# A change to a kernel

A Trainium2 kernel in raw Bass. Each change is traced through the code before it is run; then its result is given, and at the end why.

## The inputs

From the reference program:

~~~python
kernel_name = 'mk_decoder_preln_d1_seqx_r4_a85ea0'
~~~

The reference program's inputs, by name, type and shape:

~~~text
x: float32 [16, 128, 256]
ctx_1024: float32 [16, 128, 256]
L0_attn_Wq: float32 [256, 1024]
L0_attn_Wk: float32 [256, 1024]
L0_attn_Wv: float32 [256, 1024]
L0_attn_Wr: float32 [1024, 256]
L0_xattn_w_q: float32 [256, 1024]
L0_xattn_w_k: float32 [256, 1024]
L0_xattn_w_v: float32 [256, 1024]
L0_xattn_w_o: float32 [1024, 256]
L0_ffn_w_in: float32 [1024, 256]
L0_ffn_w_out: float32 [256, 512]
L0_ffn_w1: float32 [1024, 256]
L0_ffn_w2: float32 [8, 256, 512]
L0_ffn_wg: float32 [2, 256]
L0_ffn_we: float32 [8, 256]
L0_ffn_gb: float32 [2]
L0_ffn_eb: float32 [8]
~~~

## The kernel

This version passes the check below. Parts that the changes do not touch are left out, as marked.

~~~python
import itertools
from contextlib import ExitStack
import concourse.bass as bass
from concourse import mybir
F32 = mybir.dt.float32
F32R = mybir.dt.float32r
ACT = mybir.ActivationFunctionType
ALU = mybir.AluOpType
AX = mybir.AxisListType
P = 128
B, S, D = 16, 128, 256
HEADS, HD = 16, 64
INNER = HEADS * HD
HID = 512
GROUPS, PER_GROUP = 2, 4
NE = GROUPS * PER_GROUP
NG = GROUPS + NE
TOP_K = 2
# ... lines 19 to 22 left out
TPG = 4
GT = TPG * P
NGRP = B // TPG
KT = D // P
PAIRS = HEADS // 2
HT = HID // P
CHUNK = KT * INNER
WARM = 13
STAGES = 3
CHOICES = TOP_K
# ... lines 33 to 42 stand in the diff
        def sem(name):
            return ctx.enter_context(nc.semaphore(name))
        def sb(name, shape, dt=F32, stack=ctx):
            return stack.enter_context(nc.sbuf_tensor(name, shape, dt))
        def ps(name):
            return ctx.enter_context(nc.psum_tensor(name, [P, 2, 512], F32))
        xres = sb("xres", [P, B, D])
        stage = sb("stage", [P, STAGES, CHUNK])
# ... lines 51 to 55 left out
        bnst = sb("bnst", [P, TPG, 6])
        mv = sb("mv", [P, TPG, 2])
        veps = sb("veps", [P, TPG])
        rstd = sb("rstd", [P, TPG])
        mhalf = sb("mhalf", [P, TPG])
        eps = sb("eps", [P, TPG])
        psS, psW, psT, psA = ps("psS"), ps("psW"), ps("psT"), ps("psA")
        x_first = [sem(f"x_first{t}") for t in range(TPG)]
# ... lines 64 to 70 stand in the diff
        bn_done, bn_seen, mv_done, eps_done, rstd_done, z_done = (
            sem("bn_done"), sem("bn_seen"), sem("mv_done"), sem("eps_done"), sem("rstd_done"), sem("z_done"))
        rstd_seen, z_centred = sem("rstd_seen"), sem("z_centred")
        zT_mm, z_hi, z_lo = sem("zT_mm"), sem("z_hi"), sem("z_lo")
        qk_mm, q_copied, k_copied = sem("qk_mm"), sem("q_copied"), sem("k_copied")
        v_mm, v_copied = sem("v_mm"), sem("v_copied")
        s_masked = sem("s_masked")
        s_mm, min_done, exp_done, recip_done, prob_done = (
            sem("s_mm"), sem("min_done"), sem("exp_done"), sem("recip_done"), sem("prob_done"))
        pT_mm, pT0_copied, pT1_copied = sem("pT_mm"), sem("pT0_copied"), sem("pT1_copied")
        oT_mm, oT_hi, oT_lo = sem("oT_mm"), sem("oT_hi"), sem("oT_lo")
        proj_mm, res_done = sem("proj_mm"), sem("res_done")
        gate_mm, gate_biased, gate_T, gate_copied, gate_step, gate_exp = (
            sem("gate_mm"), sem("gate_biased"), sem("gate_T"), sem("gate_copied"), sem("gate_step"), sem("gate_exp"))
# ... lines 85 to 103 stand in the diff
        def rows(g):
            return xres[:, bass.ds(g * TPG, TPG), :]
        def row_tile(g, t):
            return flat(xres[:, bass.ds(g * TPG + t, 1), :])
# ... lines 108 to 125 left out
        def ln_rows(dve, g, row_g):
# ... lines 127 to 129 left out
            for t in range(TPG):
                nc.vector.tensor_scalar(z[:, t, :], row_tile(row_g, t), mv[:, t, 0:1], rstd[:, t:t + 1],
                                        ALU.subtract, ALU.mult).then_inc(z_done, 1)
        def ln_scale(pool, g):
            pool.wait_ge(mv_done, (g + 1) * TPG)
            nc.gpsimd.tensor_tensor(veps[:], mv[:, :, 1], eps[:], ALU.add).then_inc(eps_done, 1)
            pool.wait_ge(eps_done, g + 1)
            nc.gpsimd.tensor_tensor(rstd[:], veps[:], mhalf[:], ALU.pow).then_inc(rstd_done, 1)
        def ln_rows_pool(pool, g, row_g, tiles, elsewhere=1):
# ... lines 139 to 145 left out
            pool.wait_ge(z_centred, (g - elsewhere) * TPG + tiles[-1] + 1)
            for t in tiles:
                nc.gpsimd.tensor_tensor(z[:, t, :], z[:, t, :], rstd[:, t:t + 1].broadcast_to([P, D]),
                                        ALU.mult).then_inc(z_done, 1)
# ... lines 150 to 153 left out
        def z_transposes(pe, g, halves):
            pe.wait_ge(z_done, (g + 1) * TPG)
            for k, bank in halves:
                for t in range(TPG):
                    mm = nc.tensor.transpose(bank[:, t * P:(t + 1) * P], z[:, t, k * P:(k + 1) * P], ident[:])
                mm.then_inc(zT_mm, 1)
        def first_z_transposes(pe, halves):
            for t in range(TPG):
                pe.wait_ge(z_done, t + 1)
                for k, bank in halves:
                    mm = nc.tensor.transpose(bank[:, t * P:(t + 1) * P], z[:, t, k * P:(k + 1) * P], ident[:])
# ... lines 165 to 186 left out
        def gate_logits(pe, n, z_g, bank):
            pe.wait_ge(z_lo, (n + L0 + 1) * KT)
            for k in range(KT):
                mm = product(psW[0:NG, bank, :], (gws[0][:, k, :], gws[1][:, k, :]), (z_g[0][:, k, :], z_g[1][:, k, :]),
# ... lines 191 to 217 left out
        def wait_lo(eng, name):
            before = PIECES[:PIECES.index(name) + 1]
            by_pool = sum(n in BY_POOL for n in before)
            if name in BY_POOL:
                eng.wait_ge(w_lo_pool, by_pool)
            else:
                eng.wait_ge(w_lo, len(before) - by_pool)
        def piece(n, shape):
            return stage[:, n % STAGES, 0:shape[1] * shape[2]].rearrange("p (a b) -> p a b", a=shape[1])
        def load(sp, n, src):
            if n >= STAGES:
                wait_lo(sp, PIECES[n - STAGES])
            sp.dma_start(piece(n, src.shape), src).then_inc(stage_in[n % STAGES], 16)
        def weights_hi(act, n, dst, scale=1.0):
            act.wait_ge(stage_in[n % STAGES], 16 * (n // STAGES + 1))
            nc.scalar.activation(dst, piece(n, dst.shape), ACT.Copy, scale=scale).then_inc(w_hi, 1)
        def weights_lo(dve, n, dst, hi, scale=1.0):
            dve.wait_ge(w_hi, n + 1)
            nc.vector.scalar_tensor_tensor(dst, piece(n, dst.shape), scale, hi.bitcast(F32),
                                           ALU.mult, ALU.subtract).then_inc(w_lo, 1)
        def weights_lo_pool(pool, n, dst, hi):
            pool.wait_ge(w_hi, n + 1)
            nc.gpsimd.tensor_tensor(dst, piece(n, dst.shape), hi.bitcast(F32), ALU.subtract).then_inc(w_lo_pool, 1)
        def hi_lo(name, shape, stack=ctx):
            return sb(f"{name}_hi", shape, F32R, stack), sb(f"{name}_lo", shape, F32R, stack)
# ... lines 243 to 262 stand in the diff
        with att:
            def ab(name, shape, dt=F32):
                return sb(name, shape, dt, att)
            wh = [wq_hi, wk_hi, ab("wv_hi", [P, KT, INNER], F32R)]
# ... lines 267 to 269 left out
            craw = stage[:, 2, CHUNK // 2:].rearrange("p (k t) -> p k t", k=KT)
# ... lines 271 to 282 left out
            Q, K, V = 0, 1, 2
# ... lines 284 to 317 left out
            def _(sp):
                xv_ = x.rearrange("(g t p) d -> g p t d", p=P, t=TPG)
                for t in range(0, TPG, 2):
                    sp.dma_start(xres[:, t, :], xv_[0][:, t, :]).then_inc(x_first[t], 16)
                for n in range(STAGES):
                    load(sp, n, pieces[n][0])
                ctx_v = ctxT.rearrange("(k p) t -> p k t", p=P)
                sp.dma_start(graw[:], k_rows(wgate)).then_inc(gate_in, 16)
                sp.dma_start(gbias[:], bgate).then_inc(gate_in, 16)
                for n in range(STAGES, 2 * STAGES):
                    load(sp, n, pieces[n][0])
                for g in range(1, NGRP):
                    sp.dma_start(xres[:, g * TPG:(g + 1) * TPG, :], xv_[g]).then_inc(x_in[g - 1], 16)
# ... lines 331 to 338 stand in the diff
                    load(sp, n, pieces[n][0])
                for g in range(1, NGRP):
                    sp.wait_ge(c_lo, g)
                    sp.dma_start(craw, ctx_v[:, :, g * GT:(g + 1) * GT]).then_inc(ctx_in, 16)
                sp.wait_ge(c_lo, NGRP)
                for n in range(N_ATT, len(pieces)):
                    load(sp, n, pieces[n][0])
                load(sp, len(pieces), late_sources[0])
                sp.wait_ge(slots_zero, 16)
            @block.gpsimd
# ... lines 349 to 355 stand in the diff
                nc.gpsimd.affine_select(out=ident[:], in_=ident[:], compare_op=ALU.not_equal, fill=1.0, base=0,
                                        pattern=[[-1, P]], channel_multiplier=1).then_inc(consts, 1)
                nc.gpsimd.affine_select(out=mask[:], in_=mask[:], compare_op=ALU.is_ge, fill=-MASK, base=0,
                                        pattern=[[-1, P]], channel_multiplier=1).then_inc(consts, 1)
                pool.wait_ge(consts, N_CONST)
                def normalise(p, i, h):
                    pool.wait_ge(recip_done, 2 * (p + i) + h + 1)
                    r = slice(h * TPG, (h + 1) * TPG)
                    nc.gpsimd.tensor_tensor(prob[i][:, r, :], prob[i][:, r, :],
                                            rsum[i][:, r].unsqueeze(2).broadcast_to([P, TPG, P]),
                                            ALU.mult).then_inc(prob_done, 1)
                def duo(G, d, after):
# ... lines 368 to 379 left out
                    if d == LN_AT:
                        ln_scale(pool, G + 1)
                        ln_rows_pool(pool, G + 1, row_g, range(TPG))
                    for n, by_pool in swaps(G, d):
# ... lines 384 to 389 stand in the diff
                    for d in range(PEEL, DUOS):
                        duo(G, d, 0)
                    for d in range(PEEL):
                        duo(G + 1, d, 0)
# ... lines 394 to 403 left out
                nc.gpsimd.memset(earlier[:], 1.0).then_inc(ffn_ones, 1)
                nc.gpsimd.memset(before[:].bitcast(F32), 1.0).then_inc(ffn_ones, 1)
                nc.gpsimd.memset(ones[:].bitcast(F32), 1.0).then_inc(ffn_ones, 1)
# ... lines 407 to 409 left out
                pool.wait_ge(ffn_ones, 3)
                nc.gpsimd.affine_select(out=earlier[:], in_=earlier[:], compare_op=ALU.is_gt, fill=0.0, base=0,
                                        pattern=[[1, NE], [-1, NE]], channel_multiplier=0).then_inc(ffn_consts, 1)
                nc.gpsimd.affine_select(out=before[:], in_=before[:].bitcast(F32), compare_op=ALU.is_gt, fill=0.0,
                                        base=0, pattern=[[1, P]], channel_multiplier=-1).then_inc(ffn_consts, 1)
                nc.gpsimd.iota(thresholds[:], pattern=[[P, B]], base=0, channel_multiplier=0,
                               allow_small_or_imprecise_dtypes=True).then_inc(ffn_consts, 1)
                nc.gpsimd.iota(slot_ids[:], pattern=[[1, NT]], base=0, channel_multiplier=0,
                               allow_small_or_imprecise_dtypes=True).then_inc(ffn_consts, 1)
            @block.scalar
            def _(act):
                xv_ = x.rearrange("(g t p) d -> g p t d", p=P, t=TPG)
                for t in range(1, TPG, 2):
                    act.dma_start(xres[:, t, :], xv_[0][:, t, :]).then_inc(x_first[t], 16)
# ... lines 424 to 431 left out
                def pT_copy(p, i):
                    act.wait_ge(pT_mm, 2 * (p + i) + 1)
                    nc.scalar.activation(flat(pT[i][:, 0, :, :]), psT[:, 0, :], ACT.Copy).then_inc(pT0_copied, 1)
# ... lines 435 to 447 left out
                def duo(G, d, after, depth=2):
                    D = G * DUOS + d
# ... lines 450 to 484 left out
                    else:
# ... lines 486 to 496 left out
                            next_weights()
                            q_copy(p + 2, 1)
                        else:
                            z_split_hi(act, L0, Z_IN_T, z_of[ORDER[0]][0])
                            exps(p, 0, range(4, 8))
                            exps(p, 1, range(0, 8))
                            act.wait_ge(slots_zero, 16)
                            gate_bias(act, 0, above, 0)
                            oT_split(STEPS - 4, 0, psW[:, 1, :])
                            oT_split(STEPS - 4, 1, psW[:, 0, :])
                    if isinstance(G, int) and (G, d) == GATE_AT:
                        act.wait_ge(gate_in, 32)
                        nc.scalar.activation(gws[0][:], graw[:], ACT.Copy).then_inc(g_hi, 1)
# ... lines 510 to 545 left out
            def _(dve):
# ... lines 547 to 549 left out
                def pT_copy(p, i):
                    dve.wait_ge(pT_mm, 2 * (p + i) + 2)
                    nc.vector.tensor_copy(flat(pT[i][:, 1, :, :]), psT[:, 1, :]).then_inc(pT1_copied, 1)
# ... lines 553 to 570 left out
                def duo(G, d, after, causal=True, depth=2, sub=0):
                    D = G * DUOS + d
# ... lines 573 to 697 left out
            def _(pe):
# ... lines 699 to 701 left out
                def q_or_k(sub, n, jj, c_ready, z_ready, bank=None):
# ... lines 703 to 707 left out
                    for i, k in enumerate((1, 0)):
# ... lines 709 to 711 left out
                        mm = product(psW[:, n, :] if bank is None else bank, (wh[n][:, k, c], wl[n][:, k, c]), (hi[:, k, :], lo[:, k, :]),
                                     i == 0, i == KT - 1)
                    mm.then_inc(qk_mm, 1)
                def v_project(sub, half, t, bank):
# ... lines 716 to 718 left out
                    for k in range(KT):
                        mm = product(bank, (hi[:, k, r], lo[:, k, r]), (wh[V][:, k, c], wl[V][:, k, c]),
                                     k == 0, k == KT - 1)
                    mm.then_inc(v_mm, 1)
                def scores(p, i, free=True, ahead=lambda: None):
# ... lines 724 to 727 left out
                    for b in range(TPG):
# ... lines 729 to 731 left out
                        for h, r in enumerate(head_rows):
                            mm = nc.tensor.matmul(psX[i][:, h, c], q[i][r, c], kt[i][r, c], start=True, stop=True,
# ... lines 734 to 736 left out
                def p_transposes(i):
                    for n in range(2 * TPG):
                        c = slice(n * HD, (n + 1) * HD)
                        for half, r in enumerate(head_rows):
                            mm = nc.tensor.transpose(psT[:, half, c], prob[i][r, n, :], ident[r, r])
                            if n == 2 * TPG - 1:
                                mm.then_inc(pT_mm, 1)
                def weighted_values(p, i, j, bank, ahead=lambda: None):
                    pe.wait_ge(pT0_copied, p + i + 1)
                    pe.wait_ge(pT1_copied, p + i + 1)
                    for b in range(TPG):
# ... lines 748 to 750 left out
                        for h, r in enumerate(head_rows):
                            c = slice(j * P + h * HD, j * P + (h + 1) * HD)
                            mm = nc.tensor.matmul(bank[r, keys].rearrange("p (a q) -> p a q", a=2), v[:, b, c],
                                                  pT[i][:, :, h * TPG + b, :], start=True, stop=True, skip_group_check=True)
                    mm.then_inc(oT_mm, 1)
                def out_project(j, n, bank):
                    for t in (2 * n, 2 * n + 1):
                        for i in range(2):
                            mm = product(bank[:, (t % 2) * D:(t % 2 + 1) * D], (oT[i][0][:, t, :], oT[i][1][:, t, :]),
# ... lines 760 to 762 left out
                def duo(sub, G, d, after, depth=2):
# ... lines 764 to 794 left out
                    def projections(i, new, freed):
                        for n in range(2):
                            last = new and (i, n) == (1, K)
# ... lines 798 to 902 left out
        with ffn:
            def fb(name, shape, dt=F32):
                return sb(name, shape, dt, ffn)
            wouts = hi_lo("wout", [P, HT, D], ffn)
            w2s = hi_lo("w2", [P, HT, NE * D], ffn)
# ... lines 908 to 912 left out
            probs = fb("probs", [P, B, NG])
# ... lines 914 to 920 left out
            rank = fb("rank", [P, B, NE])
            wse = fb("wse", [P, B, NE])
            sel = fb("sel", [P, B, NE], F32R)
            unsel = fb("unsel", [P, B, NE])
            tiles_of = fb("tiles_of", [P, NE])
            base = fb("base", [P, NE])
            ends = fb("ends", [P, NE])
            pos = mask[:].rearrange("p (t e) -> p t e", e=NE)
# ... lines 929 to 953 stand in the diff
            Y_BANKS = [psT[:, 1, 0:D], psS[:, 0, 0:D], psS[:, 1, 0:D]]
            def hT(n, i):
                b = i % BUFS
                return w1s[n][:, b // 2, (b % 2) * HID:(b % 2 + 1) * HID].rearrange("p (k t) -> p k t", k=HT)
# ... lines 958 to 966 stand in the diff
            W2_PARTS = [(k, slice(c * INNER, (c + 1) * INNER)) for k in range(HT) for c in range(2)]
            ROUND = (range(0, B),)
            UNITS = [f"H{T}" for T in H_ORDER] + [f"S{g}{m}" for g in S_ORDER for m in range(HT)]
            BEHIND = UNITS.index("S03")
            S_UNITS = [n for n in UNITS if n[0] == "S"]
            def s_before(u):
                return sum(n[0] == "S" for n in UNITS[:u])
            block2 = ffn.enter_context(nc.Block())
            @block2.sync
            def _(sp):
                sp.wait_ge(w2_copied, 16)
                for k in range(HT):
                    sp.dma_start(w2s[1][:, k, :].bitcast(F32), w2_raw[k]).then_inc(w2_in[k], 16)
                sp.wait_ge(scattered, B * CHOICES * 16)
# ... lines 981 to 1000 stand in the diff
                pool.wait_ge(z_done, (L0 + 4) * TPG)
                weights_lo_pool(pool, N_ATT + 2, wq_lo[:], wq_hi[:])
# ... lines 1003 to 1023 stand in the diff
                    act.wait_ge(ab_mm, u + 1)
                    if u >= 2:
                        if UNITS[u - 2][0] == "S":
                            act.wait_ge(h_lo, s_before(u - 1))
                        else:
                            act.wait_ge(h_done, u - 1)
                    nc.scalar.activation(silu[:, u % 2, :], ABS[u % 2][:, 0, :], ACT.Silu).then_inc(silu_done, 1)
                def split(name):
# ... lines 1032 to 1038 stand in the diff
                    act.wait_ge(w2_in[k], 16)
                    nc.scalar.activation(w2s[0][:, k, c], w2s[1][:, k, c].bitcast(F32), ACT.Copy).then_inc(w2_hi, 1)
                def exps(r):
                    tiles = slice(ROUND[r][0], ROUND[r][-1] + 1)
                    act.wait_ge(gate_step, r * GSTEPS + 4)
                    nc.scalar.activation(flat(probs[:, tiles, :]), flat(logits[:, tiles, :]), ACT.Exp).then_inc(gate_exp, 1)
# ... lines 1045 to 1072 left out
                def expert_hi(i):
                    act.wait_ge(hT_mm, i + 1)
                    if i >= BUFS:
                        act.wait_ge(y_mm, i - BUFS + 1)
# ... lines 1077 to 1084 stand in the diff
                unit(BEHIND - 1)
                split(UNITS[BEHIND - 1])
                for i in range(NT):
                    if i + 2 < NT:
# ... lines 1089 to 1096 left out
            def _(dve):
                def chain(signal, before):
                    count = [before]
                    def link(ins):
                        count[0] += 1
                        ins.then_inc(signal, 1)
                    def linked():
                        dve.wait_ge(signal, count[0])
                    return link, linked
                def wide(ap, n):
                    return ap.unsqueeze(len(ap.shape)).broadcast_to([*ap.shape, n])
                def of_round(r):
                    tiles = slice(ROUND[r][0], ROUND[r][-1] + 1)
                    by_group = [t[:, tiles, GROUPS:NG].rearrange("p t (g e) -> p t g e", g=GROUPS) for t in (logits, probs)]
                    return tiles, logits[:, tiles, 0:GROUPS], by_group[0], probs[:, tiles, 0:GROUPS], by_group[1]
                def gate_maxima(r):
                    tiles, lg, le, _, _ = of_round(r)
                    link, linked = chain(gate_step, r * GSTEPS)
# ... lines 1115 to 1119 left out
                def gate_ranks(r, between=None):
                    tiles, _, _, pg, pe4 = of_round(r)
# ... lines 1122 to 1126 left out
                    link, linked = chain(gate_step, r * GSTEPS + 4)
# ... lines 1128 to 1161 left out
                    nc.vector.scalar_tensor_tensor(sel[:, tiles].rearrange("p t (g e) -> p t g e", g=GROUPS),
                                                   rank[:, tiles].rearrange("p t (g e) -> p t g e", g=GROUPS), TOP_K - 0.5,
                                                   wide(picked_, PER_GROUP), ALU.is_lt, ALU.mult).then_inc(sel_done, 1)
                def unselected():
                    dve.wait_ge(sel_done, 1)
                    nc.vector.tensor_scalar(unsel[:], sel[:].bitcast(F32), -BIG, BIG, ALU.mult,
                                            ALU.add).then_inc(unsel_done, 1)
                    nc.vector.tensor_tensor(wse[:], wse[:], sel[:].bitcast(F32), ALU.mult).then_inc(unsel_done, 1)
                def logits_copy(r):
                    dve.wait_ge(gate_T, NGRP)
                    first, behind = ROUND[r][0], ROUND[r][-1] + 1
                    nc.vector.tensor_copy(flat(logits[:, first:behind, :]),
                                          psW[:, 1, first * NG:behind * NG]).then_inc(gate_copied, 1)
                def unit(u):
                    name = UNITS[u]
                    dve.wait_ge(silu_done, u + 1)
                    if name[0] == "H":
                        T = int(name[1:])
                        if u >= HSLOTS + 2:
# ... lines 1181 to 1189 stand in the diff
                def split(name):
                    u, m = UNITS.index(name), int(name[2])
                    dve.wait_ge(h_hi, S_UNITS.index(name) + 1)
                    nc.vector.tensor_tensor(hids[1][:, m, :], silu[:, u % 2, :], hids[0][:, m, :].bitcast(F32),
                                            ALU.subtract).then_inc(h_lo, 1)
                def w2_lo_part(i):
                    k, c = W2_PARTS[i]
# ... lines 1197 to 1202 stand in the diff
                    dve.wait_ge(unsel_done, 2)
                    total = slots_ps[:, B, :]
                    link(nc.vector.tensor_tensor(full, wide(total, B), thresholds[:].unsqueeze(1).broadcast_to([P, NE, B]),
                                                 ALU.is_gt))
                    linked()
                    link(nc.vector.tensor_reduce(tiles_of[:], full, AX.X, ALU.add))
                    linked()
# ... lines 1210 to 1217 left out
                    linked()
                    link(nc.vector.tensor_tensor(low, pos, unsel[:], ALU.add))
                    link(nc.vector.tensor_tensor(high, pos, unsel[:], ALU.subtract))
                    linked()
                    link(nc.vector.tensor_reduce(chosen_pos[:, 0, :], low, AX.X, ALU.min))
                    link(nc.vector.tensor_reduce(chosen_pos[:, 1, :], high, AX.X, ALU.max))
                    linked()
# ... lines 1225 to 1238 stand in the diff
                        link(nc.vector.tensor_tensor(match, pos, wide(chosen_pos[:, c, :], NE), ALU.is_equal))
                    linked()
                    for match in (match1, match2):
                        link(nc.vector.tensor_tensor(match, match, wse[:], ALU.mult))
                    linked()
                    for c, match in enumerate((match1, match2)):
# ... lines 1245 to 1266 stand in the diff
                    dve.wait_ge(res_done, added_before(STEPS // 2 + 1) + bank + 1)
                    for t in (2 * bank, 2 * bank + 1):
                        ln_tile(L0 + 3, 3, t)
                ln_joined(dve, L0 + 3)
# ... lines 1271 to 1275 left out
                unit(2)
                logits_copy(0)
                dve.wait_ge(gate_copied, 1)
                dve.wait_ge(ffn_consts, 4)
# ... lines 1280 to 1285 stand in the diff
                slot_experts()
                unit(6)
# ... lines 1288 to 1293 stand in the diff
                        w2_lo_part(u - 9)
                unit(UNITS.index("S30"))
                def expert_lo(i):
                    dve.wait_ge(hT_hi, i + 1)
                    nc.vector.tensor_tensor(flat(hT(1, i)), T_BANKS[i % BUFS], flat(hT(0, i)).bitcast(F32),
                                            ALU.subtract).then_inc(hT_lo, 1)
                for u in range(UNITS.index("S30") + 1, BEHIND - 1):
                    unit(u)
                    if UNITS[u] == "S01":
                        add_shared(3)
                    split(UNITS[u - 1])
                    if UNITS[u - 1] == "S33":
# ... lines 1306 to 1336 stand in the diff
                    u = UNITS.index(name)
                    pair = ABS[u % 2]
                    if u >= 2:
                        pe.wait_ge(h_done, u - 1)
                    if u >= BEHIND:
                        pe.wait_ge(y_copied, NT - 2 if u == BEHIND else NT)
                    if name[0] == "H":
                        T = int(name[1:])
                        for half in range(2):
                            if half and between is not None:
                                between()
                            for k in range(KT):
                                mm = token_half(pair, zs[T // TPG], T % TPG, half, k)
                    else:
# ... lines 1351 to 1353 left out
                        for half in range(2):
# ... lines 1355 to 1357 left out
                            for k in range(KT):
                                mm = product(pair[:, half, :], (wins[0][:, k, c], wins[1][:, k, c]),
                                             (zs[g][0][:, k, :], zs[g][1][:, k, :]), k == 0, k == KT - 1)
                    mm.then_inc(ab_mm, 1)
                def shared_out(g):
                    n = S_ORDER.index(g)
                    wait_lo(pe, "wout")
                    if n:
                        pe.wait_ge(shared_added, 2 * n)
                    for k in range(HT):
                        pe.wait_ge(h_lo, n * HT + k + 1)
                        for t in range(TPG):
                            r = slice(t * P, (t + 1) * P)
# ... lines 1371 to 1377 stand in the diff
                    nc.tensor.matmul(slots_ps[:, 0:B, :], before[:], sel[:], start=True, stop=False, skip_group_check=True)
                    for t in range(B):
                        mm = nc.tensor.matmul(slots_ps[:, t + 1:B + 1, :], ones[:],
                                              sel[:, t, :].unsqueeze(1).broadcast_to([P, B - t, NE]), start=False,
                                              stop=t == B - 1, skip_group_check=True)
                    mm.then_inc(slot_mm, 1)
# ... lines 1384 to 1400 left out
                pe.wait_ge(ffn_consts, 4)
# ... lines 1402 to 1410 left out
                def turn(i):
                    pe.wait_ge(hl_in[i % LOADS], 16 * (i // LOADS + 1))
                    if i >= BUFS:
                        pe.wait_ge(hT_lo, i - BUFS + 1)
# ... lines 1415 to 1419 left out
                def expert(i, offset):
# ... lines 1421 to 1423 left out
                    for k in range(HT):
                        mm = product(Y_BANKS[i % BUFS], (hT(0, i)[:, k, :], hT(1, i)[:, k, :]),
# ... lines 1426 to 1474 left out
~~~

## The check

Each version is built for the chip and then run in the instruction-level simulator with its race detector on. The run must end, and the outputs must be finite and agree with the reference within bounds. A version can fail by a data race, a semaphore race, a deadlock, NaN or inf, wrong values, a read of memory that it has not written, or a refusal by the build. The simulator fills memory that was never written with NaN and refuses most reads of bytes that still belong to an earlier tile.

## Change 1, to the kernel above

~~~diff
--- before.py
+++ after.py
@@ -33,10 +33,12 @@
 NT = (CHOICES * B * S + NE * (P - 1)) // P
 SLOTS = NT * P
 LOADS = 6
-YGS = 12
 BIG = 65536.0
 BUFS = 3
-HSLOTS = 12
+YBUFS = 4
+ROW = HID + 2
+HSLOTS = 11
+PICKS = CHOICES * B * S
 def build(nc, x, ctxT, wq, wk, wv, wr, xq, xk, xv, xr, w1, win, wout, w2, wgate, bgate, out):
     ctx = ExitStack()
     with ctx:
@@ -64,7 +66,7 @@
         x_in = [sem(f"x_in{g}") for g in range(1, NGRP)]
         stage_in = [sem(f"stage_in{k}") for k in range(STAGES)]
         gate_in, ctx_in = sem("gate_in"), sem("ctx_in")
-        zeroed, consts, ffn_ones, ffn_consts = sem("zeroed"), sem("consts"), sem("ffn_ones"), sem("ffn_consts")
+        zeroed, emptied, consts, ffn_ones, ffn_consts = sem("zeroed"), sem("emptied"), sem("consts"), sem("ffn_ones"), sem("ffn_consts")
         w_hi, w_lo, w_lo_pool = sem("w_hi"), sem("w_lo"), sem("w_lo_pool")
         g_hi, g_lo = sem("g_hi"), sem("g_lo")
         c_hi, c_lo = sem("c_hi"), sem("c_lo")
@@ -85,19 +87,20 @@
         ab_mm, silu_done, h_done, h_hi, h_lo = (
             sem("ab_mm"), sem("silu_done"), sem("h_done"), sem("h_hi"), sem("h_lo"))
         shared_mm, shared_added = sem("shared_mm"), sem("shared_added")
-        slots_zero, sel_done, slot_mm, slot_step, slots_known, experts_known, weights_known = (
-            sem("slots_zero"), sem("sel_done"), sem("slot_mm"), sem("slot_step"), sem("slots_known"),
+        slots_zero, sel_done, mark_step, slot_mm, slot_step, slots_known, experts_known, weights_known = (
+            sem("slots_zero"), sem("sel_done"), sem("mark_step"), sem("slot_mm"), sem("slot_step"), sem("slots_known"),
             sem("experts_known"), sem("weights_known"))
         scattered = sem("scattered")
         w2_copied, w2_hi, w2_lo, unsel_done = sem("w2_copied"), sem("w2_hi"), sem("w2_lo"), sem("unsel_done")
         w2_in = [sem(f"w2_in{k}") for k in range(HT)]
         hl_in = [sem(f"hl_in{i}") for i in range(LOADS)]
         hT_mm, hT_hi, hT_lo, y_mm, y_copied = sem("hT_mm"), sem("hT_hi"), sem("hT_lo"), sem("y_mm"), sem("y_copied")
-        y_out = [sem(f"y_out{i}") for i in range(BUFS)]
-        yg_in = [sem(f"yg_in{i}") for i in range(YGS)]
+        y_out = [sem(f"y_out{i}") for i in range(YBUFS)]
+        ids_known, rows_marked = sem("ids_known"), sem("rows_marked")
+        yt_in = [sem(f"yt_in{g}") for g in range(NGRP)]
         added, stored = sem("added"), sem("stored")
-        hs = nc.dram_tensor("hs", [SLOTS, HID], F32, kind="Internal").ap()
-        ys = nc.dram_tensor("ys", [SLOTS, D], F32, kind="Internal").ap()
+        hs = nc.dram_tensor("hs", [SLOTS, ROW], F32, kind="Internal").ap()
+        yt = nc.dram_tensor("yt", [PICKS + P, D], F32, kind="Internal").ap()
         w2_raw = nc.dram_tensor("w2_raw", [HT, P, NE * D], F32, kind="Internal").ap()
         def flat(ap):
             return ap.rearrange("p a b -> p (a b)")
@@ -243,20 +246,25 @@
         wk_hi, wk_lo = hi_lo("wk", [P, KT, INNER])
         z1, z2 = (tuple(w[:, :, c * GT:(c + 1) * GT] for w in (wk_hi, wk_lo)) for c in range(2))
         z_of = {1: z1, 2: z2, 0: (zhi, zlo)}
-        above = sb("above", [P, HID])
-        ties = sb("ties", [P, HID])
-        logitsT = sb("logitsT", [NG, GT])
+        empty = sb("empty", [P, ROW])
+        scratch_rows = [sb(f"scratch{n}", [P, ROW]) for n in range(2)]
+        above, ties = (t[:, 0:HID] for t in scratch_rows)
+        logits_rows = sb("logits_rows", [P, ROW])
+        logitsT = logits_rows[0:NG, 0:GT]
+        marks = sb("marks", [P, B, 2])
+        expert_ids = sb("expert_ids", [P, NE])
         logits = sb("logits", [P, B, NG])
         earlier = sb("earlier", [P, NE, NE])
         before = sb("before", [P, P], F32R)
         ones = sb("ones", [P, P], F32R)
         thresholds = sb("thresholds", [P, B])
-        slot_ids = sb("slot_ids", [1, NT])
+        slot_ids = sb("slot_ids", [P, NT])
         def k_rows(w):
             return w.rearrange("(k p) n -> p k n", p=P)
         def chunk(c):
-            return stage[:, c // 4, (c % 4) * HID:(c % 4 + 1) * HID]
-        H_AT = (6, 7, 8, 9, 10, 11, 0, 1, 2, 3, 4, 5)
+            return flat(stage[:])[:, c * ROW:(c + 1) * ROW]
+        FIRST_ROWS = 5
+        H_AT = (6, 7, 8, 9, 10, 0, 1, 2, 3, 4, 5)
         wq_hi = sb("wq_hi", [P, KT, INNER], F32R)
         wq_lo = sb("wq_lo", [P, KT, INNER], F32R)
         att = ExitStack()
@@ -331,8 +339,9 @@
                 for n in range(2 * STAGES, N_SELF):
                     load(sp, n, pieces[n][0])
                 sp.wait_ge(zeroed, 3)
+                sp.wait_ge(emptied, 2)
                 sp.dma_start(hs.rearrange("(t p) d -> p t d", p=P),
-                             above[:].unsqueeze(1).broadcast_to([P, NT, HID])).then_inc(slots_zero, 16)
+                             empty[:].unsqueeze(1).broadcast_to([P, NT, ROW])).then_inc(slots_zero, 16)
                 sp.dma_start(w2_raw, w2.rearrange("(k p) n -> k p n", p=P)).then_inc(w2_copied, 16)
                 sp.dma_start(craw, ctx_v[:, :, 0:GT]).then_inc(ctx_in, 16)
                 for n in range(N_SELF, N_ATT):
@@ -349,7 +358,7 @@
             def _(pool):
                 nc.gpsimd.memset(ident[:], 0.0).then_inc(zeroed, 1)
                 nc.gpsimd.memset(mask[:], 0.0).then_inc(zeroed, 1)
-                nc.gpsimd.memset(above[:], 0.0).then_inc(zeroed, 1)
+                nc.gpsimd.memset(empty[:], 0.0).then_inc(zeroed, 1)
                 nc.gpsimd.memset(mhalf[:], -0.5).then_inc(consts, 1)
                 nc.gpsimd.memset(eps[:], EPS).then_inc(consts, 1)
                 pool.wait_ge(zeroed, 3)
@@ -384,6 +393,13 @@
                         if by_pool:
                             weights_lo_pool(pool, n, pieces[n][2], pieces[n][1])
                 ln_scale(pool, 0)
+                nc.gpsimd.iota(empty[:, HID:HID + 1], pattern=[[0, 1]], base=PICKS, channel_multiplier=1,
+                               allow_small_or_imprecise_dtypes=True).then_inc(emptied, 1)
+                nc.gpsimd.memset(empty[:, HID + 1:ROW], -1.0).then_inc(emptied, 1)
+                nc.gpsimd.iota(marks[:, :, 0], pattern=[[CHOICES * P, B]], base=0, channel_multiplier=CHOICES,
+                               allow_small_or_imprecise_dtypes=True).then_inc(emptied, 1)
+                nc.gpsimd.iota(expert_ids[:], pattern=[[1, NE]], base=0, channel_multiplier=0,
+                               allow_small_or_imprecise_dtypes=True).then_inc(emptied, 1)
                 for d in range(PEEL):
                     duo(0, d, 0)
                 with pool.Fori(0, NGRP - 1) as G:
@@ -929,25 +945,25 @@
             chosen_pos = fb("chosen_pos", [P, CHOICES, B])
             slot = fb("slot", [P, CHOICES, B], mybir.dt.int32)
             weight = fb("weight", [P, CHOICES, B])
-            expert_of = fb("expert_of", [1, NT])
-            offsets = fb("offsets", [1, NT], mybir.dt.int32)
+            expert_of = flat(unsel[:])[:, 0:NT]
+            offsets = flat(rank[:])[0:1, 0:NT].bitcast(mybir.dt.int32)
+            ids = flat(probs[:])[:, 0:NT].bitcast(mybir.dt.int32)
             def scratch(t, n):
                 return t[:, n * B * NE:(n + 1) * B * NE].rearrange("p (t e) -> p t e", e=NE)
             low, high, match1, match2 = scratch(above, 0), scratch(above, 1), scratch(ties, 0), scratch(ties, 1)
             full = above[:, 2 * B * NE:3 * B * NE].rearrange("p (e t) -> p e t", t=B)
             before_e = above[:, 3 * B * NE:3 * B * NE + NE * NE].rearrange("p (a b) -> p a b", a=NE)
-            passed = logitsT[0:1, 0:NT * NE].rearrange("p (i e) -> p i e", e=NE)
+            passed = logits_rows[:, 0:NT * NE].rearrange("p (i e) -> p i e", e=NE)
             H_ORDER = [g * TPG + t for g in ORDER for t in range(TPG)]
             S_ORDER = (3, 0, 1, 2)
-            AHEAD = B - 2
             OUT_ORDER = [g * TPG + t for g in S_ORDER for t in range(TPG)]
-            def h_slot(T):
+            def h_row(T):
                 n = H_ORDER.index(T)
                 if n < HSLOTS:
                     return chunk(H_AT[n])
-                if n < HSLOTS + 2:
-                    return flat(z[:, 2 * (n - HSLOTS):2 * (n - HSLOTS) + 2, :])
-                return (above, ties)[n - HSLOTS - 2][:]
+                if n == HSLOTS:
+                    return flat(z[:])[:, 0:ROW]
+                return (empty, logits_rows, *scratch_rows)[n - HSLOTS - 1][:]
             slots_ps = psW[:, 0, 0:(B + 1) * NE].rearrange("p (t e) -> p t e", e=NE)
             ABS = [psS, psT]
             T_BANKS = [psW[:, 0, :], psW[:, 1, :], psT[:, 0, :]]
@@ -958,9 +974,10 @@
             def hl(i):
                 return chunk(i % LOADS)
             def y_rows(i):
-                return z[:, i % BUFS, :]
-            def yg(n):
-                return chunk(LOADS + n % YGS // 2)[:, (n % 2) * D:(n % 2 + 1) * D]
+                return z[:, i % YBUFS, :]
+            def y_of(c, T):
+                first = (T * CHOICES + c) * D
+                return flat(w2s[0][:]).bitcast(F32)[:, first:first + D]
             GSTEPS = 19
             N0 = PIECES.index("wout")
             late = [(late_sources[0], wouts[0][:], wouts[1][:])]
@@ -981,20 +998,29 @@
                 def load_slots(i):
                     if i >= LOADS:
                         sp.wait_ge(hT_mm, i - LOADS + 1)
+                        sp.wait_ge(ids_known, i - LOADS + 1)
                     sp.dma_start(hl(i), hs[i * P:(i + 1) * P, :]).then_inc(hl_in[i % LOADS], 16)
-                for i in range(LOADS):
+                for i in range(NT):
                     load_slots(i)
-                for i in range(NT):
-                    if i + LOADS < NT:
-                        load_slots(i + LOADS)
-                    sp.wait_ge(y_copied, i + 1)
-                    sp.dma_start(ys[i * P:(i + 1) * P, :], y_rows(i)).then_inc(y_out[i % BUFS], 16)
-                for i, T in enumerate(OUT_ORDER):
-                    if T // TPG == S_ORDER[-1]:
-                        sp.wait_ge(shared_added, 2 * NGRP)
+                for b in range(YBUFS):
+                    sp.wait_ge(y_out[b], 16 * len(range(b, NT, YBUFS)))
+                for g in S_ORDER:
+                    group = flat(w2s[0][:]).bitcast(F32)[:, g * TPG * CHOICES * D:(g + 1) * TPG * CHOICES * D]
+                    sp.dma_start(group.rearrange("p (t d) -> p t d", t=TPG),
+                                 yt[g * GT * CHOICES:(g + 1) * GT * CHOICES, :].rearrange(
+                                     "(t p c) d -> p t (c d)", p=P, c=CHOICES)).then_inc(yt_in[g], 16)
+                for i, T in enumerate(OUT_ORDER[:B - TPG]):
+                    if i % TPG == 0:
+                        sp.wait_ge(shared_added, 2 * (i // TPG + 1))
                     sp.wait_ge(added, CHOICES * (i + 1))
                     sp.dma_start(out[T * P:(T + 1) * P, :], xres[:, T, :]).then_inc(stored, 16)
-                sp.wait_ge(stored, 16 * B)
+                last = S_ORDER[-1] * TPG
+                for n in range(2):
+                    sp.wait_ge(shared_added, 2 * NGRP - 1 + n)
+                    T = last + 2 * n
+                    sp.dma_start(out[T * P:(T + 2) * P, :].rearrange("(t p) d -> p t d", p=P),
+                                 xres[:, T:T + 2, :]).then_inc(stored, 16)
+                sp.wait_ge(stored, 16 * (B - TPG + 2))
             @block2.gpsimd
             def _(pool):
                 ln_scale(pool, L0 + 3)
@@ -1003,21 +1029,19 @@
                 pool.wait_ge(slots_zero, 16)
                 pool.wait_ge(slots_known, 1)
                 for u, T in enumerate(H_ORDER):
+                    pool.wait_ge(rows_marked, 1 if u < FIRST_ROWS else 8)
                     pool.wait_ge(h_done, u + 1)
                     for c in range(CHOICES):
                         d = nc.gpsimd.indirect_dma_start(
-                            hs[:, :], bass.IndirectOffsetOnAxis(ap=slot[:, c, T:T + 1], axis=0), h_slot(T), None,
-                            bounds_check=SLOTS - 1, oob_is_err=False)
+                            hs[:, :], bass.IndirectOffsetOnAxis(ap=slot[:, c, T:T + 1], axis=0), h_row(T), None, bounds_check=SLOTS - 1,
+                            oob_is_err=False)
                         d.then_inc(scattered, 16)
-                for b in range(BUFS):
-                    pool.wait_ge(y_out[b], (NT // BUFS) * 16)
-                for n in range(B * CHOICES):
-                    if n >= YGS:
-                        pool.wait_ge(added, n - YGS + 1)
-                    T, c = OUT_ORDER[n // CHOICES], n % CHOICES
+                for i in range(NT):
+                    pool.wait_ge(ids_known, i + 1)
+                    pool.wait_ge(y_copied, i + 1)
                     nc.gpsimd.indirect_dma_start(
-                        yg(n), None, ys[:, :], bass.IndirectOffsetOnAxis(ap=slot[:, c, T:T + 1], axis=0),
-                        bounds_check=SLOTS - 1, oob_is_err=False).then_inc(yg_in[n % YGS], 16)
+                        yt[:, :], bass.IndirectOffsetOnAxis(ap=ids[:, i:i + 1], axis=0), y_rows(i), None,
+                        bounds_check=PICKS + P - 1, oob_is_err=False).then_inc(y_out[i % YBUFS], 16)
             @block2.scalar
             def _(act):
                 def unit(u):
@@ -1032,7 +1056,7 @@
                     u, g, m = UNITS.index(name), int(name[1]), int(name[2])
                     act.wait_ge(h_done, u + 1)
                     if S_ORDER.index(g):
-                        act.wait_ge(shared_mm, S_ORDER.index(g))
+                        act.wait_ge(shared_mm, 2 * S_ORDER.index(g))
                     nc.scalar.activation(hids[0][:, m, :], silu[:, u % 2, :], ACT.Copy).then_inc(h_hi, 1)
                 def w2_hi_part(i):
                     k, c = W2_PARTS[i]
@@ -1077,8 +1101,8 @@
                     nc.scalar.activation(flat(hT(0, i)), T_BANKS[i % BUFS], ACT.Copy).then_inc(hT_hi, 1)
                 def copy_rows(i):
                     act.wait_ge(y_mm, i + 1)
-                    if i >= BUFS:
-                        act.wait_ge(y_out[i % BUFS], 16 * (i // BUFS))
+                    if i >= YBUFS:
+                        act.wait_ge(y_out[i % YBUFS], 16 * (i // YBUFS))
                     nc.scalar.activation(y_rows(i), Y_BANKS[i % BUFS], ACT.Copy).then_inc(y_copied, 1)
                 expert_hi(0)
                 expert_hi(1)
@@ -1181,9 +1205,9 @@
                             dve.wait_ge(weights_known, 2)
                         elif u < HSLOTS and H_AT[u] < 4:
                             wait_lo(dve, "win")
-                        elif u < HSLOTS and H_AT[u] in (4, 5):
+                        if u < HSLOTS and H_AT[u] in (3, 4, 5):
                             wait_lo(dve, "wout")
-                        dst = h_slot(T)
+                        dst = h_row(T)[:, 0:HID]
                     else:
                         dst = silu[:, u % 2, :]
                     nc.vector.tensor_tensor(dst, ABS[u % 2][:, 1, :], silu[:, u % 2, :], ALU.mult).then_inc(h_done, 1)
@@ -1197,6 +1221,27 @@
                     dve.wait_ge(w2_hi, i + 1)
                     nc.vector.tensor_tensor(w2s[1][:, k, c], w2s[1][:, k, c].bitcast(F32), w2s[0][:, k, c].bitcast(F32),
                                             ALU.subtract).then_inc(w2_lo, 1)
+                def marked(rows, tiles):
+                    nc.vector.tensor_copy(rows, marks[:, tiles, :]).then_inc(rows_marked, 1)
+                def chunk_marks(first, n):
+                    return flat(stage[:])[:, first * ROW:(first + n) * ROW].rearrange("p (c r) -> p c r", r=ROW)[:, :, HID:ROW]
+                def last_choices():
+                    link, linked = chain(mark_step, 0)
+                    dve.wait_ge(sel_done, 1)
+                    dve.wait_ge(emptied, 4)
+                    link(nc.vector.tensor_tensor(match1, sel[:].bitcast(F32),
+                                                 expert_ids[:].unsqueeze(1).broadcast_to([P, B, NE]), ALU.mult))
+                    linked()
+                    link(nc.vector.tensor_reduce(marks[:, :, 1], match1, AX.X, ALU.max))
+                    linked()
+                    marked(chunk_marks(H_AT[0], FIRST_ROWS), slice(H_ORDER[0], H_ORDER[0] + FIRST_ROWS))
+                def other_marks():
+                    dve.wait_ge(slots_zero, 16)
+                    wait_lo(dve, "wout")
+                    for u in (5, 8):
+                        marked(chunk_marks(H_AT[u], 3), slice(H_ORDER[u], H_ORDER[u] + 3))
+                    for T in H_ORDER[HSLOTS:]:
+                        marked(h_row(T)[:, HID:ROW].unsqueeze(1), slice(T, T + 1))
                 def slots():
                     link, linked = chain(slot_step, 0)
                     dve.wait_ge(slot_mm, 1)
@@ -1225,14 +1270,14 @@
                     nc.vector.tensor_copy(slot[:], chosen_pos[:]).then_inc(slots_known, 1)
                 def slot_experts():
                     link, linked = chain(slot_step, 10)
-                    link(nc.vector.tensor_tensor(passed, ends[0:1, :].unsqueeze(1).broadcast_to([1, NT, NE]),
+                    link(nc.vector.tensor_tensor(passed, ends[:].unsqueeze(1).broadcast_to([P, NT, NE]),
                                                  wide(slot_ids[:], NE), ALU.is_le))
                     linked()
-                    link(nc.vector.tensor_reduce(expert_of[:], passed, AX.X, ALU.add))
-                    linked()
-                    link(nc.vector.tensor_scalar(expert_of[:], expert_of[:], float(NE - 1), float(D), ALU.min, ALU.mult))
-                    linked()
-                    nc.vector.tensor_copy(offsets[:], expert_of[:]).then_inc(experts_known, 1)
+                    link(nc.vector.tensor_reduce(expert_of, passed, AX.X, ALU.add))
+                    linked()
+                    link(nc.vector.tensor_scalar(expert_of, expert_of, float(NE - 1), None, ALU.min))
+                    linked()
+                    nc.vector.tensor_scalar(offsets, expert_of[0:1, :], float(D), None, ALU.mult).then_inc(experts_known, 1)
                 def slot_weights():
                     link, linked = chain(slot_step, 13)
                     for c, match in enumerate((match1, match2)):
@@ -1245,22 +1290,22 @@
                         nc.vector.tensor_reduce(weight[:, c, :], match, AX.X, ALU.add).then_inc(weights_known, 1)
                 def add_shared(g):
                     n = S_ORDER.index(g)
-                    dve.wait_ge(shared_mm, n + 1)
                     if n == NGRP - 1:
-                        dve.wait_ge(added, AHEAD * CHOICES)
+                        dve.wait_ge(added, B * CHOICES)
                     for i in range(2):
+                        dve.wait_ge(shared_mm, 2 * n + i + 1)
                         half = flat(xres[:, g * TPG + 2 * i:g * TPG + 2 * i + 2, :])
                         nc.vector.tensor_tensor(half, psA[:, i, :], half, ALU.add).then_inc(shared_added, 1)
                 def add_routed(i):
                     T = OUT_ORDER[i]
-                    if i < B - TPG or i >= AHEAD:
+                    if i < B - TPG and i % TPG == 0:
                         dve.wait_ge(shared_added, 2 * (i // TPG + 1))
+                    if i % TPG == 0:
+                        dve.wait_ge(yt_in[T // TPG], 16)
                     for c in range(CHOICES):
-                        n = i * CHOICES + c
-                        dve.wait_ge(yg_in[n % YGS], 16 * (n // YGS + 1))
                         if c:
-                            dve.wait_ge(added, n)
-                        nc.vector.scalar_tensor_tensor(xres[:, T, :], yg(n), weight[:, c, T:T + 1], xres[:, T, :],
+                            dve.wait_ge(added, CHOICES * i + c)
+                        nc.vector.scalar_tensor_tensor(xres[:, T, :], y_of(c, T), weight[:, c, T:T + 1], xres[:, T, :],
                                                        ALU.mult, ALU.add).then_inc(added, 1)
                 for bank in range(2):
                     residual(dve, STEPS // 2 + 1, NGRP - 1, bank, psW[:, bank, :])
@@ -1280,6 +1325,7 @@
                 gate_maxima(0)
                 gate_ranks(0, between=3)
                 unselected()
+                last_choices()
                 unit(4)
                 slots()
                 unit(5)
@@ -1288,6 +1334,7 @@
                 slot_weights()
                 unit(7)
                 weights_lo(dve, N0, late[0][2], late[0][1])
+                other_marks()
                 for u in range(8, 16):
                     unit(u)
                     if 9 <= u < 15:
@@ -1306,31 +1353,37 @@
                         w2_lo_part(6)
                         w2_lo_part(7)
                 split(UNITS[BEHIND - 2])
+                def slot_rows(i):
+                    dve.wait_ge(hl_in[i % LOADS], 16 * (i // LOADS + 1))
+                    nc.vector.scalar_tensor_tensor(ids[:, i:i + 1], hl(i)[:, HID + 1:ROW], expert_of[:, i:i + 1],
+                                                   hl(i)[:, HID:HID + 1], ALU.is_equal, ALU.add).then_inc(ids_known, 1)
                 expert_lo(0)
                 expert_lo(1)
                 unit(BEHIND - 1)
                 split(UNITS[BEHIND - 1])
+                slot_rows(0)
+                slot_rows(1)
                 for i in range(2, NT):
                     expert_lo(i)
+                    slot_rows(i)
                 dve.wait_ge(weights_known, 2)
                 unit(BEHIND)
                 unit(BEHIND + 1)
                 split(UNITS[BEHIND])
                 routed = iter(range(B))
                 add_shared(0)
-                for name, n in (("S11", 2), ("S12", 1), ("S13", 1), ("S20", 2), ("S21", 2), ("S22", 1), ("S23", 1)):
+                for name, n in (("S11", 2), ("S12", 2), ("S13", 1), ("S20", 3), ("S21", 3), ("S22", 3), ("S23", 1)):
                     u = UNITS.index(name)
                     unit(u)
                     split(UNITS[u - 1])
+                    if name == "S20":
+                        add_shared(1)
                     for _ in range(n):
                         add_routed(next(routed))
-                    if name == "S20":
-                        add_shared(1)
                 split(UNITS[-1])
                 for i in routed:
-                    if i == AHEAD:
-                        add_shared(2)
                     add_routed(i)
+                add_shared(2)
             @block2.tensor
             def _(pe):
                 def unit(name, between=None):
@@ -1371,7 +1424,8 @@
                             mm = product(psA[:, t // 2, (t % 2) * D:(t % 2 + 1) * D], (hids[0][:, k, r], hids[1][:, k, r]),
                                          (wouts[0][:, k, :], wouts[1][:, k, :]), k == 0 and t % 2 == 0, k == HT - 1,
                                          skip_group_check=True)
-                    mm.then_inc(shared_mm, 1)
+                            if k == HT - 1 and t % 2:
+                                mm.then_inc(shared_mm, 1)
                 def slot_counts():
                     pe.wait_ge(sel_done, 1)
                     pe.wait_ge(gate_copied, 1)
~~~

### Trace

**1. Hunks in order.**
- Constants: YGS is removed. YBUFS=4, ROW=514, HSLOTS=11 and PICKS=4096 arrive. NT=(4096+1016)//128=39.
- Semaphores: `emptied`, `mark_step`, `ids_known`, `rows_marked` and `yt_in[4]` are new, and `y_out` has 4. DRAM `hs` becomes [4992,514]; `yt` [4224,256] replaces `ys`.
- SBUF: `empty`, two scratch rows, `logits_rows`, `marks` and `expert_ids` are new, and `slot_ids` covers 128 partitions. Chunks are 514 wide and H_AT drops 11.
- SP zero fill reads `empty`; Pool's memset moves from `above` to `empty`, and Pool adds two iotas for marks and ids, and the iota/memset of the two tag columns.
- `expert_of`, `offsets` and `ids` alias `unsel`, `rank` and `probs`; `h_row` and `y_of` are new views.
- SP: slot loads, y loads and stores. Pool: tagged row scatters, then y scatters.
- ACT: `shared_mm` counts doubled, y ring of 4. DVE: marks, `slot_rows`, new tail. PE: two `shared_mm` increments per group.

**2. Do the chunks fit and miss live weights?** `stage` has 3*2048=6144 floats; 11*514=5654. The wout piece holds HT*D=1024 floats. Slot 1 starts at 2048, so it would end at 3072. Chunk 6 starts at 3084, chunk 5 ends at 3084, and chunk 3 is 1542..2056, crossing into slot 1. The code waits for win when `H_AT[u] < 4`, and for wout when `H_AT[u] in (3, 4, 5)`; chunk 3 takes both. The slots of win and wout are inferred from these waits and the load order.

**3. Do the mark writes land in a piece still being read?** `other_marks` waits only on wout, and win is subtracted by Pool on another semaphore. It writes columns 512, 1026 and so on in slot 0. `unit(5)` has H_AT[5]=0 and executes `wait_lo(dve, "win")` earlier on the DVE, so win is closed. wout's own subtraction is awaited by `wait_lo(dve, "wout")`. `last_choices` touches only chunks 6 to 10.

**4. Tags in the late rows.** H_ORDER[11:] has five rows: z, empty, logits_rows, two scratch rows. The z columns 512:514 were transpose input. `logits_copy` waits `gate_T` at NGRP first, so every group's gate logits exist, and with them every z transpose. `empty` is the source of the zero fill; `dve.wait_ge(slots_zero, 16)` orders the overwrite. The other three use columns above 511, which no scratch view reaches. Units 13 to 15 wait `weights_known` at 2, after `passed` and the matches are finished.

**5. Counts of `rows_marked`.** One from `last_choices`, two chunk groups, five single rows: 8. Pool waits 1 for u<5 and 8 after. FIRST_ROWS=5 covers u=0..4. The tile slices need H_ORDER contiguous over 0..4, 5..7 and 8..10. ORDER is not printed; both (0,1,2,3) and (1,2,0,3) satisfy it.

**6. Zero fill.** Pool zeroes `empty` and passes `zeroed>=3` before writing its tag columns, so the two writes are ordered. SP waits `emptied` 2, which the two column writes supply first on the in-order Pool stream. Do SP and Pool block each other? Pool reaches them after `ln_scale(pool, 0)`, which depends on x loads issued at SP's start. There is no cycle. The tags are 4096+p and -1.

**7. Do the ids name the right pick?** Marks column 0 is T*256+2p, i.e. 2*token. Column 1 is the larger selected expert. `slot_rows` gives (expert == larger) + 2*token. Positions grow with expert, so `chosen_pos[:,0]` (min) is the smaller expert and matches c=0. Padding tags -1 never match and yield 4096+p, within bound 4223. Every value is exact in fp32.

**8. Aliases and operands.** `unsel` is last read for low/high, then `linked()` follows before `slot_experts`. `rank` is dead after sel, and `probs` after wse. `passed` is 39*8=312 columns. `ends` comes from all-partition sums through `ones`, hence is equal in every row. Three links from 10 give 13, where `slot_weights` starts. `slot_rows` uses [P,1] SBUF operands starting at partition 0, so the two-input quadrant hazard of the Trainium skill's VectorE page does not arise.

**9. Slot loop.** Load 6 waits `hT_mm`≥1 and `ids_known`≥1; load 38 waits 33 for both. So no tag is overwritten before its read, and `hl_in` cannot be filled by a later load. Scatter i waits `ids_known` and `y_copied` at i+1. Copy 4 waits y_out[0]≥16; copy 38 waits y_out[2]≥144. DVE produces ids i before ids i+1, with no wait on y. No cycle appears.

**10. Do y scatters collide in `yt`?** Real rows are distinct. Padding rows 4096+p recur: unused final tiles, say 37 and 38, write the same spare rows with no wait between them, since the ring orders only tiles four apart. The Trainium skill's DMA page says that DMAs through one engine or queue are not ordered. Those bytes are never loaded: the group loads cover rows 0..4095. Values are therefore unaffected whichever lands. Whether the detector resolves indirect rows is not printed; the hs scatters before the change also go out without waits, but to distinct rows. This question stays partly open.

**11. Loading y.** SP waits all 39 completions (10,10,10,9 times 16), so w2s[0]'s last matmul is finished. The view holds 4*2048=8192 floats, and 16*2*256=8192. `y_of` and "(t p c) d -> p t (c d)" agree. Row 11 in z was scattered before `scattered` reached 512, ahead of any y copy.

**12. Tail.** PE increments `shared_mm` at t=1 and t=3 of the last k, one per psA bank; DVE waits 2n+i+1, and ACT waits 2n. Routed trips: 2+2+1+3+3+3+1=15, then one. i=8 falls in S21, after `add_shared(1)` in S20. Group 2 is routed first; `add_shared(2)` then waits `added` 32. PE's wait of 6 on `shared_added` is already met. Stores: 12 plus 2, hence 16*14.

**13. Space.** Growth is near 2 KiB per partition (`empty` plus small items, less two removed tiles); the total cannot be formed from the printed lines.

**14. Weighing.** No certain fault is found. The riskiest new access is the repeated spare-row write, a possible B; for values it is closed by the y load stopping at `(g + 1) * GT * CHOICES`, which excludes those rows. A pass is the likelier forecast.

Verdict before the run: it passes the check (chance of passing: 72 in 100).

### Result

The version failed with a data race.

~~~text
RaceCondition: Single-core race (core 0)
WRITE(yt) without proper synchronization with prior op WRITE(yt) that updates y_out1 to 16, but this WRITE only waited on y_out1 >= 0. Both are SDMA packets (numbered per (queue, engine) ring, over the whole run, in the order their producers registered them): prior is packet #33 on SWDGE queue 0 (qPoolDynamic) engine 6; current is packet #36 on SWDGE queue 0 (qPoolDynamic) engine 6: same ring (engine 6), but no packet from #33 up to (not including) #36 carries DMB or WB, and a bit on the later packet itself orders nothing before it. Remedy: DMB or WB on the earlier packet (or one between them) [cut]
Prior Instruction I-6079 :  PL DMACopy out=[dt.float32@yt_set:[[256, 4224], [1, 256]]] in=[dt.float32@z_set+256:[[1024, 128], [1, 256]], dt.int32@probs_set+1:[[160, 128], [1, 1]], R[Pool_val_4223_6077]] queue=qPoolDynamic mode=Copy oob_is_err=False cce_op=AluOpType.bypass single_packet=False ant_dge_precooked=False  update:S[y_out1]+=16
Current Instruction I-6094 :  PL DMACopy out=[dt.float32@yt_set:[[256, 4224], [1, 256]]] in=[dt.float32@z_set:[[1024, 128], [1, 256]], dt.int32@probs_set+4:[[160, 128], [1, 1]], R[Pool_val_4223_6092]] queue=qPoolDynamic mode=Copy oob_is_err=False cce_op=AluOpType.bypass single_packet=False ant_dge_precooked=False  update:S[y_out0]+=16
~~~

## Trying a fix

Step 10 found it: scatter 1 (`probs_set+1`, `y_out1` to 16) and scatter 4 (`probs_set+4`) both write `yt`, likely one spare row. The message is cut after its remedy. Waiting on the preceding scatter in Pool's loop orders every pair; ring reuse orders only distance four.

~~~diff
--- before.py
+++ after.py
@@ -1040,4 +1040,6 @@
                     pool.wait_ge(ids_known, i + 1)
                     pool.wait_ge(y_copied, i + 1)
+                    if i:
+                        pool.wait_ge(y_out[(i - 1) % YBUFS], 16 * ((i - 1) // YBUFS + 1))
                     nc.gpsimd.indirect_dma_start(
                         yt[:, :], bass.IndirectOffsetOnAxis(ap=ids[:, i:i + 1], axis=0), y_rows(i), None,
~~~

Each scatter is issued only after its predecessor's full increment, so all `yt` writes form a chain. For i=4 the wait is `y_out[3]` at 16, and `y_out[1]` was awaited before scatter 2. The next increment of an awaited semaphore comes from scatter i+3, after the wait, so no early count arises. No space is added and no cycle appears. The cost is less overlap between scatters; a second fault in the new tail could still show. Chance of passing: 80 in 100.

The patched version passed the check.

The run confirms that the reported race is gone; the patched version was not run on a chip. The patch cures the fault but adds more order than needed: it chains all 39 scatters, also those of tiles that share no row, and the overlap between them is given up. Tiles still share spare rows, now one after another. "ring reuse orders only distance four" is false: Pool and ACT issue in order, so it orders distance four and more.

## Why change 1 failed

The deciding rule is that within one ring a later packet's write is not ordered after an earlier packet's write, and nothing is ordered across engines. The Trainium skill's DMA page gives the remedy, a wait on the first DMA's completion before the second is issued.

Before the change, SP stored tile i to `ys[i * P:(i + 1) * P, :]`. Those rows were distinct for every tile, so stores in flight together needed no order. After it, padding in partition p of any tile goes to row 4096+p of `yt`, so two tiles with padding in the same partition write one row, and tiles one to three apart have no wait between their scatters.

On a chip the racing bytes do no harm by the code: loads of `yt` stop at row 4095, so whichever write lands last is never read. Not run.

The trace in hindsight. Step 10 reached a pair of this kind and let it go: "Those bytes are never loaded ... Values are therefore unaffected whichever lands." That argues against wrong values, while the check also fails a version for a data race, with no condition that the bytes be read. The step then left open whether the detector resolves indirect rows. If the detector checks these writes at all, either answer gave a fault: resolved rows collide at 4096+p, and whole-tensor extents collide everywhere. The `hs` scatters of the passing kernel, unordered but to distinct rows, already ruled out whole-tensor extents.

The step's example, unused final tiles such as 37 and 38, was too narrow: the reported tiles are 1 and 4, and any tile that an expert fills only in part has padding. Its "only tiles four apart" was also inexact. Because Pool and ACT issue in order, scatter i+4 and every later one follow scatter i; tiles one to three apart are unordered, and 1 and 4 are three apart. Step 7 computed 4096+p and checked only the bound 4223, not uniqueness across tiles. Step 14 kept the access as "a possible B" and called it closed only "for values", yet it found "no certain fault" and forecast a pass. The patched version leaves the ids alone and passes with the scatters ordered, so no second fault was hidden behind this one.

To carry over. When several DMAs in flight write one tensor, check that their rows, dump rows for padding included, are distinct across all DMAs that no semaphore orders. That nobody reads the rows answers wrong values, not the race check.
